# A change to a kernel

A Trainium2 kernel in raw Bass. Each change is traced through the code before it is run; then its result is given, and at the end why.

## The inputs

The reference program's inputs, by name, type and shape:

~~~text
L0_attn_x: float32 [8, 512, 128]
L0_attn_w_qkv: float32 [384, 128]
L0_attn_b_qkv: float32 [384]
L0_attn_w_out: float32 [128, 128]
L0_attn_b_out: float32 [128]
L0_ffn_w_gate: float32 [352, 128]
L0_ffn_w_up: float32 [352, 128]
L0_ffn_w_down: float32 [128, 352]
L1_attn_slope_rate: float32 [8, 1, 1]
L1_attn_qkvu_w: float32 [512, 128]
L1_attn_qkvu_b: float32 [512]
L1_attn_out_w: float32 [128, 128]
L1_attn_out_b: float32 [128]
L1_attn_theta: float32 [8, 1, 16]
L1_ffn_w_gate: float32 [352, 128]
L1_ffn_w_up: float32 [352, 128]
L1_ffn_w_down: float32 [128, 352]
L2_attn_Wq: float32 [128, 128]
L2_attn_Wk: float32 [128, 128]
L2_attn_Wv: float32 [128, 128]
L2_attn_Wo: float32 [128, 128]
L2_attn_pek: float32 [257, 8]
L2_attn_pev: float32 [257, 8]
L2_ffn_wqkv: float32 [2, 128, 1536]
L2_ffn_q_scale: float32 [2, 64]
L2_ffn_k_scale: float32 [2, 64]
L2_ffn_wo: float32 [2, 512, 128]
L2_ffn_ln_g: float32 [2, 128]
L2_ffn_ln_b: float32 [2, 128]
L2_ffn_w1: float32 [2, 128, 682]
L2_ffn_b1: float32 [2, 682]
L2_ffn_w2: float32 [2, 341, 128]
L2_ffn_b2: float32 [2, 128]
L3_attn_wq: float32 [128, 128]
L3_attn_bq: float32 [128]
L3_attn_wu: float32 [128, 128]
L3_attn_bu: float32 [128]
L3_ffn_router_w: float32 [8, 128]
L3_ffn_w1: float32 [8, 128, 512]
L3_ffn_w2: float32 [8, 512, 128]
~~~

## The kernel

This version passes the check below. Parts that the changes do not touch are left out, as marked.

~~~python
from contextlib import ExitStack
import numpy as np
import concourse.bass as bass
from concourse import mybir
F32 = mybir.dt.float32
BF16 = mybir.dt.bfloat16
I32 = mybir.dt.int32
U32 = mybir.dt.uint32
ALU = mybir.AluOpType
ACT = mybir.ActivationFunctionType
AX = mybir.AxisListType
P = 128
B, S, D = 8, 512, 128
NT = B * S // P
TB = S // P
H = 16
# ... lines 17 to 104 left out
def layernorm_stage(nc, stage, X, XN, XNT, ident):
    with Scope(nc, stage) as s:
# ... lines 107 to 115 left out
        def _(dve):
# ... lines 117 to 119 left out
            dve.tensor_tensor(mean[:], st[:, :, 1], st[:, :, 4], ALU.add)
            dve.tensor_tensor(t1[:], st[:, :, 1], st[:, :, 4], ALU.subtract)
            dve.tensor_tensor(var[:], st[:, :, 2], st[:, :, 5], ALU.add)
# ... lines 123 to 125 left out
            dve.tensor_scalar(var[:], var[:], 1.0 / D, LN_EPS, ALU.mult, ALU.add)
            dve.drain()
            dve.scalar_tensor_tensor(var[:], t1[:], 0.25, var[:], ALU.mult, ALU.add).then_inc(var_ready, 1)
# ... lines 129 to 135 left out
            dve.tensor_scalar(t1[:], t1[:], -0.5, 1.5, ALU.mult, ALU.add)
# ... lines 137 to 151 left out
        def _(act):
            act.wait_ge(var_ready, 1)
            act.activation(rstd[:], var[:], ACT.Sqrt).then_inc(sd_ready, 1)
            act.sem_inc(xt_copied, 1)
# ... lines 156 to 161 left out
        def _(pool):
            pool.sem_inc(xn_copied, 1)
# ... lines 164 to 169 left out
        def _(pe):
            pe.sem_inc(xt_ready, 1)
# ... lines 172 to 190 left out
def transpose_weights(nc, stage, ident, jobs):
    n = len(jobs)
    with Scope(nc, stage) as s:
# ... lines 194 to 196 left out
        turned, copied = s.sem("turned"), s.sem("copied")
        block = s.block()
        @block.sync
        def _(sp):
            for i, (src, dst) in enumerate(jobs):
                if i >= 2:
                    sp.wait_ge(turned, i - 1)
# ... lines 204 to 206 left out
        def _(pe):
            for i, (src, dst) in enumerate(jobs):
# ... lines 209 to 212 left out
                pe.transpose(pt[0:b, i % 2, 0:a], ring[0:a, i % 2, 0:b], ident[0:a, 0:a]).then_inc(turned, 1)
        @block.scalar
        def _(act):
            for i, (src, dst) in enumerate(jobs):
                a, b = src.shape
                act.wait_ge(turned, i + 1)
                act.activation(dst, pt[0:b, i % 2, 0:a], ACT.Copy).then_inc(copied, 1)
def softmax_heads(nc, stage, ident, qd3, kd3, out_d, mode, masks=None, extra=None, vall=None, skew=None):
# ... lines 221 to 224 left out
    with Scope(nc, stage) as s:
# ... lines 226 to 242 left out
        scores_ready, max_ready, probs_ready = s.sem("scores_ready"), s.sem("max_ready"), s.sem("probs_ready")
# ... lines 244 to 273 left out
        def _(sp):
# ... lines 275 to 295 left out
            def load_bias(hd, h):
                sp.wait_ge(rel_stored[h], 16 * visits(hd))
                sp.sem_inc(sp_passed, 1)
                if not (isinstance(hd, int) and hd < 4):
                    sp.wait_ge(max_ready, 4 * (hd - 3))
# ... lines 301 to 310 left out
            def load_band(hd, h, visit):
                sp.wait_ge(band_stored[h], 16 * (visit + 1))
                sp.sem_inc(sp_passed, 1)
# ... lines 314 to 349 left out
        def _(pool):
# ... lines 351 to 356 left out
            pool.sem_inc(init_done, 1)
# ... lines 358 to 499 left out
        def _(dve):
            def quad(b, u, prev):
                sl = u % 2
                qd = 4 * b + u
                for n in range(16):
# ... lines 505 to 507 left out
                    if skew is not None:
# ... lines 509 to 514 left out
                        else:
                            dve.sem_inc(dve_passed, 1)
                        win = s_ps[:, n % 4, w - ww:w]
                        dve.tensor_tensor_reduce(win, win, BIAS[:, h, j, 2 * P - ww:2 * P], 1.0,
                                                 far_max[:, n:n + 1] if w > ww else -3.0e38, ALU.add, ALU.max, nmax[:, n:n + 1])
                        dve.drain()
                        dve.tensor_scalar(nmax[:, n:n + 1], nmax[:, n:n + 1], -1.0, None, ALU.mult).then_inc(max_ready, 1)
# ... lines 522 to 526 left out
                    else:
                        dve.tensor_reduce(nmax[:, n:n + 1], s_ps[:, n % 4, 0:width(n % 4)], AX.X, ALU.max,
                                          negate=True).then_inc(max_ready, 1)
# ... lines 530 to 544 left out
        def _(act):
# ... lines 546 to 548 left out
            def quad(b, u, prev):
# ... lines 550 to 557 left out
                for n in range(16):
                    N = 16 * qd + n
                    w = width(n % 4)
                    act.wait_ge(max_ready, N + 1)
# ... lines 562 to 602 left out
def project_out(nc, stage, X, out_d, w, bias, ones_row, full):
    with Scope(nc, stage) as s:
# ... lines 605 to 608 left out
        normed, y_ready, added = s.sem("normed"), s.sem("y_ready"), s.sem("added")
# ... lines 610 to 632 left out
        def _(dve):
            dve.sem_inc(added, 1)
# ... lines 635 to 639 left out
            with dve.Fori(0, B // 2) as i:
                for u in range(2):
                    norm(2 * i + u, u, i)
                for u in range(2):
                    b = 2 * i + u
                    dve.wait_ge(y_ready, 2 + b)
                    dve.tensor_tensor(X[:, ds(4 * b, TB), :].rearrange("p a f -> p (a f)"), y_ps[:, u, :],
                                      X[:, ds(4 * b, TB), :].rearrange("p a f -> p (a f)"), ALU.add).then_inc(added, 1)
        @block.tensor
        def _(pe):
            pe.sem_inc(y_ready, 1)
            with pe.Fori(0, B // 2) as i:
                for u in range(2):
                    b = 2 * i + u
                    pe.wait_ge(normed, b + 1)
                    pe.wait_ge(added, 1 + 2 * i)
# ... lines 656 to 743 left out
def turned_attention(nc, stage, X, qd3, kd3, od, rd, w, bias, ident_bf, full, scale=1.0, vall=None, fixed=None,
# ... lines 745 to 747 left out
    with Scope(nc, stage) as s:
# ... lines 749 to 762 left out
        scores_ready, max_ready, hilo = s.sem("scores_ready"), s.sem("max_ready"), s.sem("hilo")
# ... lines 764 to 772 left out
        normed, y_ready, added = s.sem("normed"), s.sem("y_ready"), s.sem("added")
# ... lines 774 to 798 left out
        def freed(kind, k):
            return {"s": max_ready, "m": mt_copied, "v": vr_ready, "y": added}[kind], k + 1
# ... lines 801 to 891 left out
        def _(pool):
            pool.wait_ge(bias_loaded, 16)
            pool.tensor_tensor(X[:], X[:], bass.AP(BIAS[:].tensor, BIAS[:].offset, [list(BIAS[:].ap[0]), [0, NT], [1, D]]), ALU.add).then_inc(biased, 1)
# ... lines 895 to 1020 left out
        def _(dve):
# ... lines 1022 to 1026 left out
            for t in range(-LEAD, END):
                a = t + LEAD
                if a < STEPS:
# ... lines 1030 to 1032 left out
                    dve.tensor_reduce(NM[:, T % 2, j, p, :], s_ps[:, ring["s", a] % 2, :, 0:width(j)], AX.X, ALU.max,
                                      negate=True).then_inc(max_ready, 1)
# ... lines 1035 to 1046 left out
                if y is not None:
# ... lines 1048 to 1051 left out
                    dve.tensor_tensor(x, s_ps[:, ring["y", y] % 2, 0, 0:2 * P], x, ALU.add).then_inc(added, 1)
# ... lines 1053 to 1089 left out
def bcast(ap, n):
    return bass.AP(ap.tensor, ap.offset, [list(d) for d in ap.ap] + [[0, n]])
# ... lines 1092 to 1095 left out
def fp4(dve, x, q, sc, inv, t, m):
# ... lines 1097 to 1107 left out
    dve.tensor_tensor(blocks(t), blocks(x), bcast(inv, FP4_BLOCK), ALU.mult)
# ... lines 1109 to 1113 left out
    dve.tensor_tensor(t, t, m, ALU.add)
# ... lines 1115 to 1117 left out
    return dve.tensor_tensor(blocks(q), blocks(t), bcast(sc, FP4_BLOCK), ALU.mult)
CH = [(0, P), (P, P), (2 * P, FF - 2 * P)]
def fp4_weights(nc, stage, ident, w_gate, w_up, w_down, WGU, WD):
    with Scope(nc, stage) as s:
# ... lines 1122 to 1125 left out
        loaded, rounded, turned, copied = s.sem("loaded"), s.sem("rounded"), s.sem("turned"), s.sem("copied")
# ... lines 1127 to 1143 left out
        def _(pe):
            for k, (i, c0, n, r, dst) in enumerate(turns):
# ... lines 1146 to 1148 left out
                pe.transpose(pt[0:n, k % 2, 0:r], raw[0:r, i, c0:c0 + n], ident[0:r, 0:r]).then_inc(turned, 1)
        @block.scalar
        def _(act):
            for k, (i, c0, n, r, dst) in enumerate(turns):
                act.wait_ge(turned, k + 1)
                act.activation(dst, pt[0:n, k % 2, 0:r], ACT.Copy).then_inc(copied, 1)
def fp4_ffn(nc, stage, X, XN, ident, WGU, WD):
    NBX, NBH = S // FP4_BLOCK, TB * FF // FP4_BLOCK
    with Scope(nc, stage) as s:
# ... lines 1158 to 1169 left out
        def _(dve):
# ... lines 1171 to 1174 left out
            dve.sem_inc(y_added, 1)
            round_x(0)
            def batch(b, more):
# ... lines 1178 to 1188 left out
                dve.tensor_tensor(xs, y_ps[:], xs, ALU.add).then_inc(y_added, 1)
# ... lines 1190 to 1236 left out
def newton_rstd(dve, rstd, var, t):
# ... lines 1238 to 1241 left out
    dve.tensor_scalar(t, t, -0.5, 1.5, ALU.mult, ALU.add)
    dve.drain()
    return dve.tensor_tensor(rstd, rstd, t, ALU.mult)
def linear_attention(nc, stage, X, XNT, ident, c, slope, theta, bias, out_bias, WT, WO):
    with Scope(nc, stage) as s:
# ... lines 1247 to 1271 left out
        names = ("loaded", "tables_a", "tables_b", "tables_c", "qk_ready", "silu_done", "feat_ready", "vu_ready", "vu_copied", "kt_ready",
                 "kt_copied", "st_ready", "cb_ready", "e_ready", "ed_ready", "o_ready", "ob_ready",
                 "uo_ready", "ut_ready", "ut_copied", "y_ready", "y_copied", "ms_ready", "sd_ready")
        (loaded, tables_a, tables_b, tables_c, qk_ready, silu_done, feat_ready, vu_ready, vu_copied, kt_ready, kt_copied, st_ready,
         cb_ready, e_ready, ed_ready, o_ready, ob_ready, uo_ready, ut_ready, ut_copied, y_ready,
# ... lines 1277 to 1282 left out
        def _(sp):
# ... lines 1284 to 1297 left out
            sp.sem_inc(tables_a, 1)
# ... lines 1299 to 1304 left out
        def _(dve):
# ... lines 1306 to 1314 left out
            dve.tensor_scalar(kk[:], ang[:], float(1 / (2 * np.pi)), c["quarter"][:, 0:1], ALU.mult, ALU.add)
            dve.drain()
            dve.tensor_scalar(kk[:], kk[:], ROUND, None, ALU.add)
# ... lines 1318 to 1320 left out
            for part in TWO_PI:
                dve.scalar_tensor_tensor(ang[:], kk[:], -part, ang[:], ALU.mult, ALU.add)
                dve.drain()
            dve.tensor_scalar(ang[:], ang[:], c["quarter"][:, 1:2], None, ALU.add)
# ... lines 1325 to 1327 left out
            dve.sem_inc(tables_b, 1)
            dve.wait_ge(tables_c, 1)
            with dve.Fori(0, B) as b:
# ... lines 1331 to 1338 left out
                for g in range(2):
                    dve.tensor_tensor(CB[:, g, 0:3, :], CB[:, g, 0:3, :], vu_ps[:, g, 192:384].rearrange("p (j d) -> p j d", d=64), ALU.add)
# ... lines 1341 to 1354 left out
                dve.tensor_reduce(MS[:, ds(4 * b, TB)], OB[:].rearrange("p (j f) -> p j f", j=TB), AX.X, ALU.add)
# ... lines 1356 to 1358 left out
            dve.tensor_scalar(MS[:], MS[:], 1.0 / D, 1e-6, ALU.mult, ALU.add).then_inc(ms_ready, 1)
# ... lines 1360 to 1365 left out
            dve.tensor_tensor(X[:], X[:], bt, ALU.add)
            dve.drain()
            with dve.Fori(0, NT) as t:
                xs = X[:, ds(t, 1), :].rearrange("p a f -> p (a f)")
                dve.scalar_tensor_tensor(xs, YP[:, ds(t, 1), :].rearrange("p a f -> p (a f)"), RT[:, ds(t, 1)], xs,
                                         ALU.mult, ALU.add)
        @block.scalar
        def _(act):
# ... lines 1374 to 1379 left out
            with act.Fori(0, B) as b:
# ... lines 1381 to 1390 left out
                act.wait_ge(o_ready, b + 1)
# ... lines 1392 to 1397 left out
        def _(pe):
            pe.wait_ge(tables_b, 1)
            pe.sem_inc(vu_ready, 1)
            def batch(i, u):
# ... lines 1402 to 1443 left out
                last.then_inc(o_ready, 1)
# ... lines 1445 to 1456 left out
def relative_tables(nc, stage, ident, pek, pev, skew_base, skew_d, rel_k, rel_v):
    with Scope(nc, stage) as s:
# ... lines 1459 to 1464 left out
        loaded, less_far, turned, split, stored, stacked = (
            s.sem(n) for n in ("loaded", "less_far", "turned", "split", "stored", "stacked"))
# ... lines 1467 to 1485 left out
        def _(dve):
# ... lines 1487 to 1492 left out
            dve.sem_inc(less_far, 1)
            dve.wait_ge(turned, 1)
# ... lines 1495 to 1498 left out
        def _(pe):
            pe.wait_ge(less_far, 1)
            pe.transpose(pt[0:HD, 0:P], near[:, 0, :], ident[:]).then_inc(turned, 1)
# ... lines 1502 to 1507 left out
def route(nc, stage, XNT, routerT, c, COEF):
    with Scope(nc, stage) as s:
# ... lines 1510 to 1527 left out
        def _(pe):
            pe.sem_inc(logits_ready, 1)
# ... lines 1530 to 1542 left out
        def _(act):
            act.sem_inc(logits_copied, 1)
# ... lines 1545 to 1552 left out
        def _(dve):
# ... lines 1554 to 1562 left out
            dve.tensor_tensor(E1[:], L[:], bcast(m[:], NE), ALU.subtract).then_inc(shifted, 1)
            dve.wait_ge(exped, 1)
            step(dve.tensor_reduce(m[:], E1[:], AX.X, ALU.add))
            step(dve.reciprocal(m[:], m[:]))
            step(dve.tensor_tensor(E1[:], E1[:], bcast(m[:], NE), ALU.mult))
            for k, v in enumerate((v1, v2)):
                step(dve.tensor_reduce(v[:], E1[:], AX.X, ALU.max))
                step(dve.tensor_tensor(T1[:], E1[:], bcast(v[:], NE), ALU.is_equal))
                step(dve.tensor_tensor(T1[:], T1[:], iota, ALU.mult))
                step(dve.tensor_reduce(idx[:], T1[:], AX.X, ALU.min))
                dve.tensor_tensor(OHs[k][:], iota, bcast(idx[:], NE), ALU.is_equal).then_inc(onehot_ready, 1)
                dve.drain()
                if k == 0:
                    step(dve.scalar_tensor_tensor(E1[:], OHs[0][:], -2.0, E1[:], ALU.mult, ALU.add))
            step(dve.tensor_tensor(gs[:], v1[:], v2[:], ALU.add))
            step(dve.reciprocal(gs[:], gs[:]))
            for k, v in enumerate((v1, v2)):
# ... lines 1580 to 1582 left out
                step(dve.tensor_tensor_scan(pre[:].rearrange("p e t -> p (e t)"), keep_scan[:].rearrange("p e t -> p (e t)"),
                                            tot[:].rearrange("p e t -> p (e t)"), 0.0, ALU.mult, ALU.add))
                step(dve.tensor_tensor(CUM[:], c_ps[:, k, 0:NT * NE].rearrange("p (t e) -> p t e", e=NE),
                                       pre[:].rearrange("p e t -> p t e"), ALU.add))
                step(dve.tensor_tensor(CUM[:], CUM[:], OHs[k][:], ALU.mult))
                step(dve.tensor_reduce(pos[:], CUM[:], AX.X, ALU.add))
# ... lines 1589 to 1591 left out
                step(dve.tensor_tensor(T1[:], OHs[k][:], bcast(pos[:], NE), ALU.mult))
                step(dve.tensor_tensor(COEF[:], COEF[:], T1[:], ALU.add))
def experts(nc, stage, X, XNT, COEF, W1, W2):
    NF = EF // P
    with Scope(nc, stage) as s:
# ... lines 1597 to 1624 left out
            batch(0)
            with pe.Fori(1, B) as b:
                batch(b)
        @block.scalar
        def _(act):
            def batch(b):
                for e in range(NE):
                    n = NE * b + e
                    if not (isinstance(b, int) and n < 2):
                        act.wait_ge(y_ready, n - 1)
                    for f in range(NF):
                        act.wait_ge(h_ready, NF * n + f + 1)
                        act.activation(HT[:, e % 2, f, :], h_ps[:, f, :], ACT.Gelu).then_inc(h_gelu, 1)
            batch(0)
            with act.Fori(1, B) as b:
                batch(b)
        @block.vector
        def _(dve):
            cf = COEF[:].rearrange("p t e -> p (t e)")
            with dve.Fori(0, B) as b:
                for e in range(NE):
                    dve.wait_ge(y_ready, NE * b + e + 1)
                    for j in range(TB):
                        xs = X[:, ds(4 * b + j, 1), :].rearrange("p a f -> p (a f)")
                        last = dve.scalar_tensor_tensor(xs, y_ps[:, e % 2, j * P:(j + 1) * P], cf[:, ds((4 * b + j) * NE + e, 1)], xs,
                                                        ALU.mult, ALU.add)
                    last.then_inc(y_added, 1)
                    dve.drain()
LOCH = 8
LHID = 341
LINNER = LOCH * 64
# ... lines 1656 to 1662 stand in the diff
END = PERIOD * (NV - 1) + FEED + 7
RSQRT = float(0x5F3759DF)
def rsqrt_seed(dve, y, x):
    dve.tensor_scalar(y.bitcast(I32), x.bitcast(I32), 1, None, ALU.logical_shift_right)
    dve.drain()
    return dve.tensor_scalar(y.bitcast(I32), y.bitcast(I32), -1.0, RSQRT, ALU.mult, ALU.add)
def rsqrt_steps(eng, y, x, t):
    for _ in range(3):
        eng.tensor_tensor(t, y, y, ALU.mult)
        eng.drain()
        eng.tensor_tensor(t, t, x, ALU.mult)
        eng.drain()
        eng.tensor_scalar(t, t, -0.5, 1.5, ALU.mult, ALU.add)
        eng.drain()
        last = eng.tensor_tensor(y, y, t, ALU.mult)
        eng.drain()
    return last
def local_network(nc, stage, X, XNT, YT, ident, c, w):
    with Scope(nc, stage) as s:
        WQKV, WO = s.sb("WQKV", [P, 2, 3 * LINNER]), s.sb("WO", [P, 2, 4, P])
        W1, W2 = s.sb("W1", [P, 2, 2 * LHID]), s.sb("W2", [P, 2, 3, P])
        B1, B2, GB = s.sb("B1", [P, 2, 2, 3]), s.sb("B2", [P, 2]), s.sb("GB", [P, 2, 2])
        TAB = c["TAB"]
        centre, ones, mean_of = s.sb("centre", [P, P]), s.sb("ones", [P, P]), s.sb("mean_of", [P, 1])
        HT = s.sb("HT", [P, S])
        SQ, T2 = s.sb("SQ", [P, 2, LINNER]), s.sb("T2", [P, 2, LINNER])
        QK = s.sb("QK", [P, TB, 2, LINNER])
        V = s.sb("V", [P, 2, TB, 2, LINNER])
        NRM, RN, NT1 = s.sb("NRM", [P, TB, 2, LOCH]), s.sb("RN", [P, TB, 2, LOCH]), s.sb("NT1", [P, TB, 2, LOCH])
        QT, KT = s.sb("QT", [P, 4, S]), s.sb("KT", [P, 4, LQ + S])
        MX, SM = s.sb("MX", [P, 2, LOCH]), s.sb("SM", [P, 2, LOCH])
        PB, PT = s.sb("PB", [P, 2, LOCH, P]), s.sb("PT", [P, 2, LOCH, P])
        OT, Y2 = s.sb("OT", [P, 4, S]), s.sb("Y2", [P, S])
        H2, VE, H2N = s.sb("H2", [P, S]), s.sb("VE", [P, S]), s.sb("H2N", [P, S])
        VAR, RS, TN, DIAG = s.sb("VAR", [P, TB]), s.sb("RS", [P, TB]), s.sb("TN", [P, TB]), s.sb("DIAG", [P, TB, P])
# ... lines 1698 to 1704 stand in the diff
        m = {n: s.sem(n) for n in names}
        v_shifted = [s.sem("v_shifted0"), s.sem("v_shifted1")]
        block = s.block()
        def heads(a):
            return a.rearrange("p (h d) -> p h d", h=LOCH)
        def over_heads(a, lo, n):
            return bass.AP(a.tensor, a.offset + lo, [list(a.ap[0]), [0, LOCH], [1, n]])
        def at(t, d):
            v = (t - d) // PERIOD
            return v if (t - d) % PERIOD == 0 and 0 <= v < NV else None
        def stream(v):
            cols = slice(v % B * S, (v % B + 1) * S)
            return XNT[:, cols] if v < B else YT[:, cols]
        where = {}
        def freed(kind, v, a=0, i=0):
            n = 2 * (TB * v + a) + i + 1
            return {"q": (m["turned"], n), "v": (m["v_copied"], TB * v + a + 1), "t": (m["qkt_copied"], n),
                    "s": (m["probs_ready"], TB * v + a + 1), "pa": (m["pt_act"], TB * v + a + 1),
                    "pd": (m["pt_dve"], TB * v + a + 1), "o": (m["o_copied"], TB * v + a + 1), "w": (m["y2_ready"], v + 1),
                    "ce": (m["hn_ready"], v + 1), "var": (m["vseed_ready"], v + 1), "rs": (m["rs_copied"], v + 1),
                    "gate": (m["gelu_ready"], 3 * v + a + 1), "up": (m["fh_ready"], 3 * v + a + 1),
                    "f": (m["y_done"], v + 1), "x": (m["x_done"], v - B + 1)}[kind]
        @block.tensor
        def _(pe):
            holder, until = {}, [0] * 8
            def take(n, t, *key):
                bank = min(range(0, 8, n), key=lambda k: max(until[k:k + n]))
                for k in range(bank, bank + n):
                    if k in holder:
                        pe.wait_ge(*freed(*holder[k]))
                    holder[k], until[k] = key, t
                where[key] = bank
                return ps[:, bank, :] if n == 1 else ps[:, bank:bank + 2, :]
            def scores(v, j, t):
                both = take(2, t + 1, "s", v, j)
                pe.wait_ge(m["qkt_copied"], 2 * (TB * v + j) + 2)
# ... lines 1741 to 1749 left out
                last.then_inc(m["s_ready"], 1)
            def turn_probs(v, j, t):
                n = TB * v + j
                halves = take(1, t + 1, "pa", v, j), take(1, t + 1, "pd", v, j)
# ... lines 1754 to 1757 left out
            def attend(v, j, t):
                n = TB * v + j
                out = take(1, t + 1, "o", v, j)
                if j == 0:
                    pe.wait_ge(v_shifted[v % 2], 32 * (v // 2 + 1))
                pe.wait_ge(m["pt_act"], n + 1)
                pe.wait_ge(m["pt_dve"], n + 1)
                for q in range(4):
                    for blk in range(2):
                        for par in range(2):
                            h = 2 * q + par
                            last = pe.matmul(out[64 * par:64 * par + 64, q * P + LQ * blk:q * P + LQ * blk + LQ],
                                             V[:, v % 2, j, 1 - blk, 64 * h:64 * h + 64], PT[:, j % 2, 4 * par + q, LQ * blk:LQ * blk + LQ],
                                             start=True, stop=True)
                last.then_inc(m["o_ready"], 1)
            def project(v, j, i, t):
                out = take(1, t + 1, "v", v, j) if i == 2 else take(1, t + 1, "q", v, j, i)
                if j == 0 and i == 0:
                    pe.wait_ge(m["ht_ready"], v + 1)
                pe.matmul(out, HT[:, j * P:(j + 1) * P], WQKV[:, v // B, i * LINNER:(i + 1) * LINNER], start=True, stop=True).then_inc(m["q_ready"], 1)
            def turn_qk(v, j, i, t):
                out = take(1, t + 1, "t", v, j, i)
                pe.wait_ge(m["qk_scaled"], 2 * (TB * v + j) + i + 1)
                for q in range(4):
                    last = pe.transpose(out[:, q * P:(q + 1) * P], QK[:, j, i, q * P:(q + 1) * P], ident[:])
                last.then_inc(m["qkt_ready"], 1)
            pe.wait_ge(m["weights_in"], 1)
            pe.wait_ge(m["zeros_made"], 1)
            for n in range(2):
                for i in range(2):
                    for k, (c0, r) in enumerate(LCHUNKS):
                        last = pe.matmul(ps[0:r, 0, 6 * n + 3 * i + k:6 * n + 3 * i + k + 1], W1[:, n, i * LHID + c0:i * LHID + c0 + r], GB[:, n, 1:2],
                                         start=True, stop=True)
            last.then_inc(m["shift_ready"], 1)
# ... lines 1792 to 1799 stand in the diff
                    v = at(t, ATTEND + 4 * j)
                    if v is not None:
                        scores(v, j, t)
                    v = at(t, ATTEND + 3 + 4 * j)
                    if v is not None:
                        turn_probs(v, j, t)
# ... lines 1806 to 1816 stand in the diff
                    pe.wait_ge(m["o_copied"], TB * (v + 1))
                    for q in range(4):
                        last = pe.matmul(out, WO[:, v // B, q, :], OT[:, q, :], start=(q == 0), stop=(q == 3))
                    last.then_inc(m["wo_ready"], 1)
                v = at(t, NORM)
                if v is not None:
                    out = take(1, t + 6, "ce", v)
                    pe.wait_ge(m["h2_ready"], v + 1)
                    pe.matmul(out, centre[:], H2[:], start=True, stop=True).then_inc(m["ce_ready"], 1)
                v = at(t, NORM + 2)
                if v is not None:
                    out = take(1, t + 1, "var", v)
                    pe.wait_ge(m["cs_ready"], v + 1)
                    for j in range(TB):
                        last = pe.matmul(out[:, j:j + 1], VE[:, j * P:(j + 1) * P], mean_of[:], start=True, stop=True)
                    last.then_inc(m["var_ready"], 1)
                v = at(t, NORM + 5)
                if v is not None:
                    out = take(1, t + 1, "rs", v)
                    pe.wait_ge(m["diag_ready"], v + 1)
                    pe.matmul(out, ones[:], DIAG[:].rearrange("p j f -> p (j f)"), start=True, stop=True).then_inc(m["rs_ready"], 1)
                for step, kind in ((FEED, "gate"), (FEED + 1, "up")):
                    v = at(t, step)
                    if v is not None:
                        pe.wait_ge(m["hn_ready"], v + 1)
                        for k, (c0, n) in enumerate(LCHUNKS):
                            out = take(1, t + 1, kind, v, k)
                            cols = (LHID if kind == "gate" else 0) + c0
                            pe.matmul(out[0:n], W1[:, v // B, cols:cols + n], H2N[:], start=True, stop=True).then_inc(m[f"{kind}_ready"], 1)
                v = at(t, FEED + 3)
                if v is not None:
                    out = take(1, t + 1, "f", v)
                    pe.wait_ge(m["fh_ready"], 3 * (v + 1))
                    for k, (c0, n) in enumerate(LCHUNKS):
                        last = pe.matmul(out, W2[0:n, v // B, k, :], FH[0:n, k, :], start=(k == 0), stop=(k == 2))
                    last.then_inc(m["f_ready"], 1)
                v = at(t, FEED + 5)
                if v is not None and v >= B:
                    out = take(1, t + 1, "x", v)
                    pe.wait_ge(m["y_done"], v + 1)
                    for j in range(TB):
                        last = pe.transpose(out[:, j * P:(j + 1) * P], Y2[:, j * P:(j + 1) * P], ident[:])
                    last.then_inc(m["yt_ready"], 1)
        @block.sync
        def _(sp):
            loads = []
            for n in range(2):
                loads += [(WQKV[:, n, :], w["wqkv"][n]), (WO[:, n], w["wo"][n].rearrange("(c p) f -> p c f", p=P)), (W1[:, n, :], w["w1"][n]),
                          (B2[:, n:n + 1], column(w["b2"][n])), (GB[:, n, 0:1], column(w["ln_g"][n])), (GB[:, n, 1:2], column(w["ln_b"][n]))]
                for k, (c0, r) in enumerate(LCHUNKS):
                    loads += [(W2[0:r, n, k, :], w["w2"][n][c0:c0 + r, :])]
                    for i in range(2):
                        loads += [(B1[0:r, n, i, k:k + 1], column(w["b1"][n][i * LHID + c0:i * LHID + c0 + r]))]
            for dst, src in loads:
                sp.dma_start(dst, src).then_inc(m["loaded"], 16)
            sp.wait_ge(m["loaded"], 16 * len(loads))
# ... lines 1873 to 1879 stand in the diff
                        sp.wait_ge(m["o_ready"], TB * (v - 1))
                    sp.dma_start(V[64:P, v % 2, :, 1, :], V[0:64, v % 2, :, 0, :]).then_inc(v_shifted[v % 2], 16)
                    sp.dma_start(V[0:64, v % 2, 1:TB, 1, :], V[64:P, v % 2, 0:TB - 1, 0, :]).then_inc(v_shifted[v % 2], 16)
        @block.gpsimd
        def _(pool):
            pool.memset(HT[:], 0.0)
            pool.memset(KT[:], 0.0)
            pool.memset(H2[:], 0.0)
            pool.memset(V[0:64, :, 0, 1, :], 0.0)
            pool.memset(mean_of[:], 1.0 / D)
            pool.memset(ones[:], 1.0)
            pool.tensor_scalar(centre[:], ident[:], -1.0 / D, None, ALU.add)
            pool.drain()
            pool.sem_inc(m["zeros_made"], 1)
            pool.drain()
            for t in range(END):
                v = at(t, 0)
                if v is not None:
                    if v >= 1:
                        pool.wait_ge(m["q_ready"], 12 * v)
                    if v >= B:
                        pool.wait_ge(m["y_done"], v - B + 1)
                    y = stream(v)
                    pool.tensor_copy(HT[0:64, :], y[0:64, :])
                    pool.tensor_copy(HT[64:P, 1:S], y[64:P, 0:S - 1]).then_inc(m["ht_ready"], 1)
# ... lines 1905 to 1925 stand in the diff
                    pool.wait_ge(m["y2_ready"], v + 1)
                    if v >= 1:
                        pool.wait_ge(m["ce_ready"], v)
                    pool.tensor_copy(H2[0:64, :], Y2[0:64, :])
                    pool.tensor_copy(H2[64:P, 1:S], Y2[64:P, 0:S - 1]).then_inc(m["h2_ready"], 1)
                    pool.drain()
                v = at(t, NORM + 4)
                if v is not None:
                    pool.wait_ge(m["vseed_ready"], v + 1)
                    rsqrt_steps(pool, RS[:], VAR[:], TN[:])
                    if v >= 1:
                        pool.wait_ge(m["rs_ready"], v)
                    each = bass.AP(ident[:].tensor, ident[:].offset, [list(ident[:].ap[0]), [0, TB], [1, P]])
                    pool.tensor_tensor(DIAG[:], each, bcast(RS[:], P), ALU.mult).then_inc(m["diag_ready"], 1)
                    pool.drain()
        @block.vector
        def _(dve):
            dve.wait_ge(m["weights_in"], 1)
            dve.wait_ge(m["shift_ready"], 1)
            for k, (c0, n) in enumerate(LCHUNKS):
                b = B1[0:n].rearrange("p n i k -> p (n i) k")[:, :, k]
                dve.tensor_tensor(b, b, ps[0:n, 0, 0:12].rearrange("p (a k) -> p a k", k=3)[:, :, k], ALU.add)
            for n in range(2):
                last = dve.tensor_scalar(W1[:, n, :], W1[:, n, :], GB[:, n, 0:1], None, ALU.mult)
            dve.drain()
            dve.sem_inc(m["gain_in"], 1)
# ... lines 1952 to 1958 stand in the diff
                            dve.wait_ge(m["sq_ready"], n + 1)
                            if v >= 1:
                                dve.wait_ge(m["qkt_ready"], 2 * (TB * (v - 1) + j) + i + 1)
                            dve.tensor_tensor(heads(QK[:, j, i, :]), heads(raw), over_heads(TAB[:, v // B, i, 0, j, :], 0, 64), ALU.mult)
                            if n >= 2:
                                dve.wait_ge(m["added"], n - 1)
                            for half in range(2):
                                o, r = 32 * half, 32 - 32 * half
# ... lines 1967 to 1974 stand in the diff
                    if v is not None:
                        dve.wait_ge(m["probs_ready"], TB * v + j + 1)
                        dve.reciprocal(SM[:, j % 2, :], SM[:, j % 2, :])
                        dve.drain()
                        dve.tensor_tensor(PB[:, j % 2, :, :], PB[:, j % 2, :, :], bcast(SM[:, j % 2, :], P), ALU.mult).then_inc(m["normed"], 1)
                    v = at(t, ATTEND + 4 + 4 * j)
                    if v is not None:
                        n = TB * v + j
                        dve.wait_ge(m["pt_ready"], n + 1)
                        if n >= 2:
                            dve.wait_ge(m["o_ready"], n - 1)
                        dve.tensor_copy(PT[:, j % 2, 4:8, :], ps[:, where["pd", v, j], :].rearrange("p (q t) -> p q t", q=4)).then_inc(m["pt_dve"], 1)
                    v = at(t, ATTEND + 4 * j)
                    if v is not None:
                        dve.wait_ge(m["s_ready"], TB * v + j + 1)
# ... lines 1990 to 2003 stand in the diff
                    if v >= B + 1:
                        dve.wait_ge(m["yt_ready"], v - B)
                    dve.tensor_tensor(Y2[:], ps[:, where["w", v], :], stream(v), ALU.add).then_inc(m["y2_ready"], 1)
                v = at(t, NORM + 3)
                if v is not None:
                    dve.wait_ge(m["var_ready"], v + 1)
                    if v >= 1:
                        dve.wait_ge(m["diag_ready"], v)
                    dve.tensor_scalar(VAR[:], ps[:, where["var", v], 0:TB], 1e-5, None, ALU.add)
                    dve.drain()
                    rsqrt_seed(dve, RS[:], VAR[:]).then_inc(m["vseed_ready"], 1)
                v = at(t, NORM + 6)
                if v is not None:
                    dve.wait_ge(m["rs_copied"], v + 1)
                    dve.tensor_tensor(H2N[:], ps[:, where["ce", v], :], H2N[:], ALU.mult).then_inc(m["hn_ready"], 1)
                v = at(t, FEED + 2)
                if v is not None:
                    for k, (c0, n) in enumerate(LCHUNKS):
                        dve.wait_ge(m["gelu_ready"], 3 * v + k + 1)
                        dve.wait_ge(m["up_ready"], 3 * v + k + 1)
                        if v >= 1 and k == 0:
                            dve.wait_ge(m["f_ready"], v)
                        dve.scalar_tensor_tensor(FH[0:n, k, :], ps[0:n, where["up", v, k], :], B1[0:n, v // B, 0, k:k + 1], GE[0:n, k, :],
                                                 ALU.add, ALU.mult).then_inc(m["fh_ready"], 1)
                v = at(t, FEED + 4)
                if v is not None:
                    dve.wait_ge(m["f_ready"], v + 1)
                    if v < B:
                        to = YT[:, v * S:(v + 1) * S]
                    else:
                        dve.wait_ge(m["h2_ready"], v + 1)
                        to = Y2[:]
                    dve.scalar_tensor_tensor(to, ps[:, where["f", v], :], B2[:, v // B:v // B + 1], Y2[:], ALU.add, ALU.add).then_inc(m["y_done"], 1)
                v = at(t, FEED + 6)
                if v is not None and v >= B:
                    dve.wait_ge(m["yt_ready"], v - B + 1)
                    x = X[:, TB * (v - B):TB * (v - B + 1), :].rearrange("p j f -> p (j f)")
                    dve.tensor_tensor(x, ps[:, where["x", v], :], x, ALU.add).then_inc(m["x_done"], 1)
            dve.drain()
        @block.scalar
        def _(act):
            act.wait_ge(m["weights_in"], 1)
            act.wait_ge(m["zeros_made"], 1)
            act.wait_ge(m["gain_in"], 1)
# ... lines 2048 to 2054 stand in the diff
                            if n >= 2:
                                act.wait_ge(m["reduced"], n - 1)
                            act.activation(SQ[:, i, :], ps[:, where["q", v, j, i], :], ACT.Square).then_inc(m["sq_ready"], 1)
                for j in range(TB):
                    v = at(t, ATTEND + 4 + 4 * j)
                    if v is not None:
                        n = TB * v + j
                        act.wait_ge(m["pt_ready"], n + 1)
                        if n >= 2:
                            act.wait_ge(m["o_ready"], n - 1)
                        act.activation(PT[:, j % 2, 0:4, :], ps[:, where["pa", v, j], :].rearrange("p (q t) -> p q t", q=4), ACT.Copy).then_inc(m["pt_act"], 1)
                    v = at(t, ATTEND + 6 + 4 * j)
                    if v is not None:
                        n = TB * v + j
                        act.wait_ge(m["o_ready"], n + 1)
                        if v >= 1 and j == 0:
                            act.wait_ge(m["wo_ready"], v)
# ... lines 2072 to 2087 stand in the diff
                                act.wait_ge(m["s_ready"], TB * (v - 1) + min(j + 1, TB - 1) + 1)
                            dst = KT[:, :, LQ + j * P:LQ + (j + 1) * P] if i else QT[:, :, j * P:(j + 1) * P]
                            act.activation(dst, ps[:, where["t", v, j, i], :].rearrange("p (q t) -> p q t", q=4), ACT.Copy).then_inc(m["qkt_copied"], 1)
                for j in range(TB):
                    v = at(t, ATTEND + 1 + 4 * j)
                    if v is not None:
                        n = TB * v + j
                        act.wait_ge(m["max_ready"], n + 1)
                        if n >= 2:
                            act.wait_ge(m["pt_ready"], n - 1)
                        for h in range(LOCH):
                            last = act.activation(PB[:, j % 2, h, :], ps[:, where["s", v, j] + h // 4, (h % 4) * P:(h % 4 + 1) * P],
                                                  ACT.Exp, bias=MX[:, j % 2, h:h + 1], accum_out=SM[:, j % 2, h:h + 1])
                        last.then_inc(m["probs_ready"], 1)
                v = at(t, NORM + 1)
                if v is not None:
                    act.wait_ge(m["ce_ready"], v + 1)
                    if v >= 1:
                        act.wait_ge(m["var_ready"], v)
                    act.activation(VE[:], ps[:, where["ce", v], :], ACT.Square).then_inc(m["cs_ready"], 1)
                v = at(t, NORM + 6)
                if v is not None:
                    act.wait_ge(m["rs_ready"], v + 1)
                    if v >= 1:
                        act.wait_ge(m["up_ready"], 3 * v)
                    act.activation(H2N[:], ps[:, where["rs", v], :], ACT.Copy).then_inc(m["rs_copied"], 1)
                v = at(t, FEED + 1)
                if v is not None:
                    if v >= 1:
                        act.wait_ge(m["fh_ready"], 3 * v)
                    for k, (c0, n) in enumerate(LCHUNKS):
                        act.wait_ge(m["gate_ready"], 3 * v + k + 1)
# ... lines 2120 to 2253 left out
def network(nc, i, cst, out):
    with Scope(nc, "net") as s:
        X, XN, XNT = s.sb("X", [P, NT, P]), s.sb("XN", [P, NT, P]), s.sb("XNT", [P, B * S])
        ident = s.sb("ident", [P, P])
        turned = (nc.dram_tensor("query_rows_d", (B, KR6, H * S), BF16).ap(),
                  nc.dram_tensor("key_rows_d", (B, KR6, H * S), BF16).ap(),
                  nc.dram_tensor("heads_d", (B, H, HD + 1, S), F32).ap(), nc.dram_tensor("inverse_sums_d", (B, H, S), F32).ap())
        load_all(nc, [(X[:], token_tiles(i["L0_attn"]["x"])), (ident[:], cst["ident"])], "load")
        layernorm_stage(nc, "n0", X, XN, XNT, ident)
        causal_attention(nc, X, XNT, ident, cst, turned, i["L0_attn"])
# ... lines 2264 to 2269 left out
        relative_attention(nc, X, XN, XNT, ident, cst, turned, i["L2_attn"])
        layernorm_stage(nc, "n3", X, XN, XNT, ident)
        reshaped_attention(nc, X, XNT, ident, cst, turned, i["L3_attn"])
# ... lines 2273 to 2302 left out
~~~

## The check

Each version is built for the chip and then run in the instruction-level simulator with its race detector on. The run must end, and the outputs must be finite and agree with the reference within bounds. A version can fail by a data race, a semaphore race, a deadlock, NaN or inf, wrong values, a read of memory that it has not written, or a refusal by the build. The simulator fills memory that was never written with NaN and refuses most reads of bytes that still belong to an earlier tile.

## Change 1, to the kernel above

~~~diff
--- before.py
+++ after.py
@@ -1656,7 +1656,7 @@
 LCHUNKS = [(0, P), (P, P), (2 * P, LHID - 2 * P)]
 NV = 2 * B
 PERIOD = 16
-PROJECT, TURN, ATTEND = 1, 16, 18
+PROJECT, SCALE, ATTEND = 1, 17, 21
 OUT = ATTEND + 6 + 4 * (TB - 1) + 1
 NORM = OUT + 3
 FEED = NORM + 7
@@ -1698,7 +1698,7 @@
         GE, FH = s.sb("GE", [P, 3, S]), s.sb("FH", [P, 3, S])
         ps = s.ps("ps", [P, 8, S])
         names = ("loaded", "weights_in", "zeros_made", "gain_in", "shift_ready", "shift_in", "ht_ready", "q_ready", "sq_ready", "v_copied",
-                 "turned", "reduced", "added", "seed_ready", "rn_ready", "qk_scaled", "qkt_ready", "qkt_copied", "s_ready", "max_ready",
+                 "turned", "reduced", "added", "rn_ready", "qk_scaled", "qkt_ready", "qkt_copied", "s_ready", "max_ready",
                  "probs_ready", "normed", "pt_ready", "pt_act", "pt_dve", "o_ready", "o_copied", "wo_ready", "y2_ready", "h2_ready",
                  "ce_ready", "cs_ready", "var_ready", "vseed_ready", "diag_ready", "rs_ready", "rs_copied", "hn_ready", "gate_ready", "gelu_ready",
                  "up_ready", "fh_ready", "f_ready", "y_done", "yt_ready", "x_done")
@@ -1792,8 +1792,13 @@
             pe.wait_ge(m["gain_in"], 1)
             for t in range(END):
                 for j in range(TB):
+                    for i in range(2):
+                        v = at(t, SCALE + 1 + 4 * j + i)
+                        if v is not None:
+                            turn_qk(v, j, i, t)
+                for j in range(TB):
                     for i in range(3):
-                        v = at(t, PROJECT + 3 * j + i)
+                        v = at(t, PROJECT + 4 * j + i)
                         if v is not None:
                             project(v, j, i, t)
                 for j in range(TB):
@@ -1806,11 +1811,6 @@
                     v = at(t, ATTEND + 5 + 4 * j)
                     if v is not None:
                         attend(v, j, t)
-                for j in range(TB):
-                    v = at(t, TURN + j)
-                    if v is not None:
-                        turn_qk(v, j, 0, t)
-                        turn_qk(v, j, 1, t)
                 v = at(t, OUT)
                 if v is not None:
                     out = take(1, t + 1, "w", v)
@@ -1873,7 +1873,7 @@
             sp.sem_inc(m["weights_in"], 1)
             sp.wait_ge(m["zeros_made"], 1)
             for t in range(END):
-                v = at(t, PROJECT + 13)
+                v = at(t, PROJECT + 16)
                 if v is not None:
                     sp.wait_ge(m["v_copied"], TB * (v + 1))
                     if v >= 2:
@@ -1905,21 +1905,19 @@
                     pool.drain()
                 for j in range(TB):
                     for i in range(2):
-                        v = at(t, PROJECT + 3 * j + i + 2)
+                        v = at(t, PROJECT + 4 * j + i + 2)
                         if v is not None:
                             pool.wait_ge(m["turned"], 2 * (TB * v + j) + i + 1)
                             pool.tensor_tensor(QK[:, j, i, :], QK[:, j, i, :], T2[:, i, :], ALU.add).then_inc(m["added"], 1)
                             pool.drain()
-                v = at(t, TURN - 2)
-                if v is not None:
-                    pool.wait_ge(m["seed_ready"], v + 1)
-                    rsqrt_steps(pool, RN[:], NRM[:], NT1[:]).then_inc(m["rn_ready"], 1)
                 for j in range(TB):
-                    v = at(t, TURN - 1 + j)
-                    if v is not None:
-                        for i in range(2):
-                            last = pool.tensor_tensor(heads(QK[:, j, i, :]), heads(QK[:, j, i, :]), bcast(RN[:, j, i, :], 64), ALU.mult)
-                            last.then_inc(m["qk_scaled"], 1)
+                    for i in range(2):
+                        v = at(t, SCALE + 4 * j + i)
+                        if v is not None:
+                            if j == 0 and i == 0:
+                                pool.wait_ge(m["rn_ready"], v + 1)
+                            pool.tensor_tensor(heads(QK[:, j, i, :]), heads(QK[:, j, i, :]), bcast(RN[:, j, i, :], 64), ALU.mult
+                                               ).then_inc(m["qk_scaled"], 1)
                             pool.drain()
                 v = at(t, NORM - 1)
                 if v is not None:
@@ -1952,7 +1950,7 @@
             for t in range(END):
                 for j in range(TB):
                     for i in range(2):
-                        v = at(t, PROJECT + 3 * j + i + 1)
+                        v = at(t, PROJECT + 4 * j + i + 1)
                         if v is not None:
                             n = 2 * (TB * v + j) + i
                             raw = ps[:, where["q", v, j, i], :]
@@ -1967,8 +1965,6 @@
                                 last = dve.tensor_tensor(heads(T2[:, i, :])[:, :, o:o + 32], heads(raw)[:, :, r:r + 32],
                                                          over_heads(TAB[:, v // B, i, 1, j, :], o, 32), ALU.mult)
                             last.then_inc(m["turned"], 1)
-                            if v >= 1 and n % (2 * TB) == 0:
-                                dve.wait_ge(m["rn_ready"], v)
                             dve.tensor_reduce(NRM[:, j, i, :], heads(SQ[:, i, :]), AX.X, ALU.add).then_inc(m["reduced"], 1)
                 for j in range(TB):
                     v = at(t, ATTEND + 2 + 4 * j)
@@ -1990,14 +1986,23 @@
                         bank = where["s", v, j]
                         dve.tensor_reduce(MX[:, j % 2, :], ps[:, bank:bank + 2, :].rearrange("p a (h k) -> p (a h) k", h=4), AX.X, ALU.max,
                                           negate=True).then_inc(m["max_ready"], 1)
-                v = at(t, TURN - 2)
+                v = at(t, SCALE - 1)
                 if v is not None:
                     dve.drain()
                     dve.tensor_scalar(NRM[:], NRM[:], 1e-24, None, ALU.max)
                     dve.drain()
                     if v >= 1:
                         dve.wait_ge(m["qk_scaled"], 2 * TB * v)
-                    rsqrt_seed(dve, RN[:], NRM[:]).then_inc(m["seed_ready"], 1)
+                    rsqrt_seed(dve, RN[:], NRM[:])
+                    dve.drain()
+                    for n in range(3):
+                        dve.tensor_tensor(NT1[:], RN[:], RN[:], ALU.mult)
+                        dve.drain()
+                        dve.scalar_tensor_tensor(NT1[:], NT1[:], -0.5, NRM[:], ALU.mult, ALU.mult)
+                        dve.drain()
+                        last = dve.scalar_tensor_tensor(RN[:], NT1[:], 1.5, RN[:], ALU.add, ALU.mult)
+                        dve.drain()
+                    dve.sem_inc(m["rn_ready"], 1)
                 v = at(t, OUT + 1)
                 if v is not None:
                     dve.wait_ge(m["wo_ready"], v + 1)
@@ -2048,7 +2053,7 @@
             for t in range(END):
                 for j in range(TB):
                     for i in range(2):
-                        v = at(t, PROJECT + 3 * j + i + 1)
+                        v = at(t, PROJECT + 4 * j + i + 1)
                         if v is not None:
                             n = 2 * (TB * v + j) + i
                             act.wait_ge(m["q_ready"], 12 * v + 3 * j + i + 1)
@@ -2072,16 +2077,16 @@
                         act.activation(OT[:, :, j * P:(j + 1) * P], ps[:, where["o", v, j], :].rearrange("p (q t) -> p q t", q=4), ACT.Copy
                                        ).then_inc(m["o_copied"], 1)
                 for j in range(TB):
-                    v = at(t, PROJECT + 3 * j + 3)
+                    v = at(t, PROJECT + 4 * j + 3)
                     if v is not None:
                         act.wait_ge(m["q_ready"], 12 * v + 3 * j + 3)
                         if v >= 2:
-                            act.wait_ge(m["o_ready"], TB * (v - 1))
+                            act.wait_ge(m["o_ready"], TB * (v - 2) + j + 1)
                             act.wait_ge(v_shifted[v % 2], 32 * (v // 2))
                         act.activation(V[:, v % 2, j, 0, :], ps[:, where["v", v, j], :], ACT.Copy).then_inc(m["v_copied"], 1)
-                    v = at(t, TURN + 1 + j)
-                    if v is not None:
-                        for i in range(2):
+                    for i in range(2):
+                        v = at(t, SCALE + 2 + 4 * j + i)
+                        if v is not None:
                             n = 2 * (TB * v + j) + i
                             act.wait_ge(m["qkt_ready"], n + 1)
                             if v >= 1:
~~~

### Trace

1. Hunks in order.
- Constants: `PROJECT, SCALE, ATTEND = 1, 17, 21`. Hence OUT=40, NORM=43, FEED=50, END=297.
- `seed_ready` leaves `names`.
- PE: `turn_qk` runs first in each step, one (j,i) at 18+4j+i; projects run at 1+4j+i; the old turn block goes. This alters the order of `take` over 8 PSUM banks.
- SP: the V shift is at PROJECT+16.
- Pool: add at 3+4j+i; the Newton steps leave; scaling is at 17+4j+i and waits `rn_ready`.
- DVE: raw work at 2+4j+i; the `rn_ready` wait before the NRM reduce goes; seed and Newton on NRM, RN, NT1 at step 16.
- ACT: squares at 2+4j+i; V copy at 4+4j with `o_ready` at TB*(v-2)+j+1; QT/KT copies at 19+4j+i.

2. Newton on DVE. NT1=y², then (y²·-0.5)·x, then (NT1+1.5)·y: the same formula as `rsqrt_steps`. A `dve.drain()` follows every operation, and `sem_inc(rn_ready)` follows a drain. RN overwrites after `qk_scaled >= 8v`, and the last scale of v-1 is at 16v+14, before 16v+16. These values hold.

3. Removed `rn_ready` wait before the NRM reduce. It kept Pool's reads of NRM ahead of the next reduce. NRM is now read only on DVE, where the reduce of v+1 is issued after a drain. `seed_ready` has no remaining user in the printed lines.

4. V reuse. Attend(v-2,j) reads only block j of V[v%2], and its completion makes `o_ready` reach 4(v-2)+j+1. The shift DMAs of v-2 read half 0; ACT waits `v_shifted >= 32*(v//2)`. For v=2: 1+j and 32. Closed. The DMA writes to half 1 keep `o_ready >= TB*(v-1)`.

5. QK reuse. DVE at 16v+2+4j+i waits `qkt_ready` of turn(v-1,j,i), which PE issues at that same step. Could that turn's `take` want the bank held by q(v,j,i)? The turn is PE's first take of the step and picks the least `until`; q has `until` = t. After the heaviest step (mod 2, six takes), two older banks remain, so it picks another.

6. Same-step releases for scores. PE issues scores at ATTEND+4j; DVE waits `s_ready` at the same step for the max. Items that DVE reaches only after that wait are `y2_ready` (step 41, w bank), `hn_ready` (NORM+6=49, ce bank) and, for j=0, the `pt_dve` of j=3. Scores fall on 21, 25, 29, 33, 37, 41, 45, 49. So the question is whether a scores pair ever contains such a bank. The allocator is deterministic (min of `until`, lowest index on ties) and can be run by hand.

7. Allocation; numbers are banks, in code order.
t=1,2,3,5,6,7,9,10: 0,1,2,3,4,5,6,7. t=11,13,14,15: 0,1,2,3. t=17: 4. t=18: 5,6. t=19: 7,0. t=21: project 1, scores (2,3). t=22: 4,5. t=23: 6,0. t=24: 7,1. t=25: 2, scores (4,5). t=26: 3,0,6. t=27: 1,7. t=28: 2,4. t=29: 5, scores (0,1). t=30: 3,6,7. t=31: 2,4. t=32: 0,1. t=33: 5, scores (6,7). t=34: 3,2,4. t=35: 0,1. t=36: 5,6 (pa, pd).

8. t=37: project 7; pair keys 36, 35, 37, 38, so scores take (2,3) and avoid pd in bank 6. t=38: 4,0,1. t=39: 5,6. t=40: probs 2,3, w 7. t=41: project 0; keys 42, 41, 40, 41, so scores take (4,5) and avoid w. t=42: turn 1, project 6, attend 2.

9. t=43: turn 3, project 7, then `take(1, t + 6, "ce", v)` with v=0. `until` is 42,43,43,44,42,42,43,44, so ce takes bank 0, `until` 49. t=44: probs 4,5. t=45: project 1, scores (2,3), var 6. t=46: 7,4,5. t=47: 1,2. t=48: probs 3,6, rs 4.

10. t=49. `until` before: 49,48,48,49,49,47,49,47. Project(3,0,0) takes bank 5, giving 50. Then scores with (49-33)%16=0, so v=1, j=3: pair keys are (0,1)=49, (2,3)=49, (4,5)=50, (6,7)=49. `min` returns the first, bank 0. Bank 0's holder is ("ce", 0), so PE executes `pe.wait_ge(hn_ready, 1)` before these scores.

11. Who makes `hn_ready` reach 1? Only DVE at `at(t, NORM + 6)`, t=49, v=0. Earlier in DVE's body at t=49 stands `at(t, ATTEND + 4 * j)` with j=3, v=1: `dve.wait_ge(m["s_ready"], TB * v + j + 1)`, which is 8. `s_ready` becomes 8 only through `last.then_inc(m["s_ready"], 1)` of scores(1,3), the group PE has not issued. Both queues are in program order on these waits, so PE waits for DVE and DVE for PE.

12. Could another route release bank 0? `freed` maps "ce" to `hn_ready` only, and the prior scores leave `s_ready` at 7 (four of v=0, three of v=1). No route exists. The left-out lines 1741 to 1749 come after the take and cannot remove its wait.

13. Remaining places: scores need `qkt_copied` from step 20+4j, before 21+4j; HT refill waits `q_ready 12v`, last at 16v-1; KT reuse waits on scores from well before. The four-dimensional NRM views in `scalar_tensor_tensor` are contiguous; the Trainium skill does not say what this form's limit on dims is, so that stays a small build risk.

14. Weighing: the numeric changes and the relaxed waits appear sound. The shifted schedule makes the PSUM allocator hand the live ce bank to scores(1,3), a circular wait on every schedule. The forecast is a deadlock between PE and DVE at t=49 of `local_network`.

Verdict before the run: it deadlocks (chance of passing: 5 in 100).

### Result

The version deadlocked.

~~~text
DeadlockException: Deadlock detected!
simulate(): machine quiescent with 8 timeline(s) still parked — deadlock:
  Core 0: DVE waits for PE, PE waits for DVE.
  The program has branches, so an instruction said to be still to come may never run.
  Core 0: DVE is stuck at I-17660 (TensorReduce, kernel.py:1987): f2_run_s_ready (Sem117) is 7 and must be >= 8. PE I-11443 (Matmult, kernel.py:1747) would add 1, but comes 18 instructions after I-11425, where PE is stuck; 56 more instructions would add to it.
  Core 0: PE is stuck at I-11425 (EventSemaphore, just before kernel.py:1742): f2_run_hn_ready (Sem136) is 0 and must be >= 1. DVE I-17662 (TensorTensor, kernel.py:2023) would add 1, but comes 1 instruction after I-17660, where DVE is stuck; 15 more instructions would add to it.
  Core 0: SP is stuck at I-16025 (EventSemaphore, just before kernel.py:1881): f2_run_v_copied (Sem109) is 12 and must be >= 16. ACT I-19922 (Activation, kernel.py:2086) would add 1, but comes 19 instructions after I-19896, where ACT is stuck; 51 more instructions would add to it.
  Core 0: ACT is stuck at I-19896 (EventSemaphore, just before kernel.py:2104): f2_run_max_ready (Sem118) is 7 and must be >= 8. DVE I-17660 (TensorReduce, kernel.py:1987) would add 1, but DVE is stuck at it; 56 more instructions would add to it.
  Core 0: PL is stuck at I-16246 (TensorTensor, kernel.py:1911): f2_run_turned (Sem110) is 24 and must be >= 25. DVE I-17668 (TensorTensor, kernel.py:1965) would add 1, 
~~~

## Trying a fix

Steps 10 and 11 found it. PE needs `hn_ready` (0, needs 1) before scores(1,3), and DVE is at `s_ready` (7, needs 8), one instruction short of that increment. DVE's maximum must follow the step's bank releases, including `y2_ready` and late `pt_dve`. The message is cut at PL.

~~~diff
--- before.py
+++ after.py
@@ -1981,10 +1981,4 @@
                             dve.wait_ge(m["o_ready"], n - 1)
                         dve.tensor_copy(PT[:, j % 2, 4:8, :], ps[:, where["pd", v, j], :].rearrange("p (q t) -> p q t", q=4)).then_inc(m["pt_dve"], 1)
-                    v = at(t, ATTEND + 4 * j)
-                    if v is not None:
-                        dve.wait_ge(m["s_ready"], TB * v + j + 1)
-                        bank = where["s", v, j]
-                        dve.tensor_reduce(MX[:, j % 2, :], ps[:, bank:bank + 2, :].rearrange("p a (h k) -> p (a h) k", h=4), AX.X, ALU.max,
-                                          negate=True).then_inc(m["max_ready"], 1)
                 v = at(t, SCALE - 1)
                 if v is not None:
@@ -2045,4 +2039,11 @@
                     x = X[:, TB * (v - B):TB * (v - B + 1), :].rearrange("p j f -> p (j f)")
                     dve.tensor_tensor(x, ps[:, where["x", v], :], x, ALU.add).then_inc(m["x_done"], 1)
+                for j in range(TB):
+                    v = at(t, ATTEND + 4 * j)
+                    if v is not None:
+                        dve.wait_ge(m["s_ready"], TB * v + j + 1)
+                        bank = where["s", v, j]
+                        dve.tensor_reduce(MX[:, j % 2, :], ps[:, bank:bank + 2, :].rearrange("p a (h k) -> p (a h) k", h=4), AX.X, ALU.max,
+                                          negate=True).then_inc(m["max_ready"], 1)
             dve.drain()
         @block.scalar
~~~

At t=49 DVE reaches `hn_ready` before waiting for the scores; its `rs_copied` comes from ACT without that maximum. ACT needs `max_ready` only one step later. Bank choices stay the same, and scores always find a pair whose `until` is at most t. The turns, awaited earlier on DVE, keep at least two older banks, even after six takes. The risk left is a race in the relaxed waits that the deadlock hid; it looks small. Chance of passing: 87 in 100.

The patched version passed the check.

The run confirms that moving the maximum breaks the cycle; the patched version was not run on a chip. It cures the fault with no wait added, and ends the same hazard for the w bank and the late pd bank. It gives up issuing the maximum ahead of the step's later DVE work. "must follow the step's bank releases" is too strong: a `take` that passes over bank 0 at t=49 also breaks this cycle.

## Why change 1 failed

The deciding rule comes from the code: two in-order instruction streams, each waiting for an increment later in the other, never proceed. A bank may be reused in its release step only if the releasing instruction stands before any wait on the new group. The earlier kernel also has `t + 6`, with its ce read and a scores step both at t=46. Its different bank layout likely protected it (not recomputed here). A chip would hang too.

The trace in hindsight. The forecast of the trace was right, and steps 9 to 11 decided it. The bank sequence of steps 7 to 10 was recounted and agrees. Step 5 rested on a general count of takes. The pass of the patched version bears it out past t=49, and shows no race in the relaxed waits. Step 13 left open a build risk over the operand dims. Both versions reached the simulator, so that doubt is settled for the build.

To carry over. When a schedule shift reorders a compile-time bank allocator, replay its choices, ties included, at each step where a consumer engine waits for the new group before it releases an older bank. Matching release and reuse steps are safe only if the releasing instruction stands before that wait.
